# A change to a kernel

A Trainium2 kernel in raw Bass. Each change is traced through the code before it is run; then its result is given, and at the end why.

## The inputs

The reference program's inputs, by name, type and shape:

~~~text
L0_attn_Z_in: float32 [4, 256, 256]
L0_attn_A_l: float32 [32, 32]
L0_attn_r_l: float32 [1]
L0_attn_B_l: float32 [32, 32]
L0_attn_C_l: float32 [32, 32]
L0_ffn_rn_pre1: float32 [256]
L0_ffn_rn_pre2: float32 [256]
L0_ffn_rn_post1: float32 [256]
L0_ffn_rn_post2: float32 [256]
L0_ffn_rn_post: float32 [256]
L0_ffn_w_gate: float32 [256, 1024]
L0_ffn_w_up: float32 [256, 1024]
L0_ffn_w_down: float32 [1024, 256]
L0_ffn_router_w: float32 [256, 8]
L0_ffn_router_scale: float32 [256]
L0_ffn_per_expert_scale: float32 [8]
L0_ffn_we_gate: float32 [8, 256, 128]
L0_ffn_we_up: float32 [8, 256, 128]
L0_ffn_we_down: float32 [8, 128, 256]
L1_attn_w_dkv: float32 [128, 256]
L1_attn_w_q: float32 [256, 256]
L1_attn_w_uk: float32 [256, 128]
L1_attn_w_uv: float32 [256, 128]
L1_attn_w_o: float32 [256, 256]
L1_ffn_wg: float32 [256, 8]
L1_ffn_w1: float32 [8, 128, 256]
L1_ffn_w2: float32 [8, 256, 128]
~~~

## The kernel

This version passes the check below. Parts that the changes do not touch are left out, as marked.

~~~python
from collections import namedtuple
from contextlib import ExitStack
import concourse.bass as bass
from concourse import mybir
F32 = mybir.dt.float32
F32R = mybir.dt.float32r
U32 = mybir.dt.uint32
ALU = mybir.AluOpType
ACT = mybir.ActivationFunctionType
AX = mybir.AxisListType
P = 128
D = 256
# ... lines 13 to 15 left out
BLK = BT * P
KC = D // P
E = 8
J0 = 8
U0 = J0 + E
U1 = E
LN_EPS = 1e-5
RMS_EPS = 1e-6
# ... lines 24 to 30 left out
STAGES = ["ffn0", "attn0", "ffn0", "ffn1", "attn1", "ffn1"]
WA = 2 * D + 2 * P + D + D + 2 * D
# ... lines 33 to 35 left out
Stage = namedtuple("Stage", "s kind p k before after d0 d1")
FAR = 3.0e38
NA = 3
N_SETUP = 8
def program(nc, x_in, w0, w1, wr, pre, posts, att0, r0, ident_in, cap_in, iota_in, wa, sel_in, bias_in, out,
            stages=STAGES):
    with ExitStack() as ctx:
        def sb(name, shape, dt=F32):
            return ctx.enter_context(nc.sbuf_tensor(name, shape, dt))
        def sem(name):
            return ctx.enter_context(nc.semaphore(name))
        ps = ctx.enter_context(nc.psum_tensor("ps", [P, 8, 512], F32))
# ... lines 48 to 65 left out
        act32 = sb("act32", [P, 2, BLK])
        ah = sb("ah", [P, NA, BLK], F32R)
        al = sb("al", [P, NA, BLK], F32R)
# ... lines 69 to 81 left out
        lgt = small[0:E, :]
# ... lines 83 to 102 left out
        att = act32[:, :, :].rearrange("p s (c d) -> p s c d", c=2)
        with ExitStack() as first:
            def sb0(name, shape, dt=F32R):
                return first.enter_context(nc.sbuf_tensor(name, shape, dt))
            w0u_h = sb0("w0u_h", [P, U0, KC, 2, P])
            w0u_l = sb0("w0u_l", [P, U0, KC, 2, P])
            w0d_h = sb0("w0d_h", [P, U0, D])
            w0d_l = sb0("w0d_l", [P, U0, D])
        wa_h = sb("wa_h", [P, WA], F32R)
        wa_l = sb("wa_l", [P, WA], F32R)
        sel = sb("sel", [P, 4, 4, P], F32R)
        bias = sb("bias", [P, 3 * P])
# ... lines 115 to 118 left out
        kh, kl = ah, al
# ... lines 120 to 124 left out
        wa_raw = va[:, :, :, :].rearrange("p t h s -> p (t h s)")[:, 0:WA]
        sel_raw = pbt[:, :, :, :].rearrange("p g j q -> p (g j q)")[:, 0:16 * P]
        ot = [b[:, :, :].rearrange("p s (g q) -> p (s g) q", q=SEQ) for b in (gel, act32)]
# ... lines 128 to 144 left out
        zs_s = sem("ln_scale")
# ... lines 146 to 153 left out
        al_s = sem("act_lo_ready")
# ... lines 155 to 157 left out
        ah1_s = sem("hidden1_hi_ready")
        al1_s = sem("hidden1_lo_ready")
        down1_s = sem("down1_ready")
        lgt_ps_s = sem("logits_t_in_psum")
        lgt_s = sem("logits_t_ready")
# ... lines 163 to 167 left out
        msq_s = sem("moe_squares")
        csq_s = sem("sum_squares")
        rms_e_s = sem("rms_eps_added")
        rd_s = sem("dense_rms_ready")
        rm_s = sem("moe_rms_ready")
        rc_s = sem("sum_rms_ready")
# ... lines 174 to 178 left out
        a0_set = sem("attn0_setup")
        pt_ps_s = sem("attn0_bc_in_psum")
        mt_ps_s = sem("attn0_mt_in_psum")
        mt_s = sem("attn0_mt")
        px_s = sem("attn0_px")
        sc_ps_s = sem("attn0_scores_in_psum")
        att_s = sem("attn0_relu")
        attz_s = sem("attn0_corner")
# ... lines 187 to 193 stand in the diff
        qh_s = sem("q_hi")
        ql_s = sem("q_lo")
        c_ps = sem("ckv_in_psum")
        ch_s = sem("ckv_hi")
        cl_s = sem("ckv_lo")
        k_ps = sem("k_in_psum")
        kh_s = sem("k_hi")
        kl_s = sem("k_lo")
# ... lines 202 to 214 left out
        ob_ps = sem("out_back_in_psum")
# ... lines 216 to 223 left out
        plan, blocks = [], {"ffn0": 0, "ffn1": 0, "attn0": 0, "attn1": 0}
        for s, kind in enumerate(stages):
            plan.append(Stage(s, kind, 2 * s, blocks[kind] * (2 if kind == "attn0" else 1),
                              stages[s - 1] if s else None, stages[s + 1] if s + 1 < len(stages) else None,
                              blocks["ffn0"], blocks["ffn1"]))
            blocks[kind] += 2
        f0, norms = blocks["ffn0"], 2 * len(stages)
        routed = {}
        for st in plan:
            if st.kind.startswith("ffn"):
                for b in range(2):
                    routed[st.kind, st.k + b] = len(routed)
        def zt_count(p):
            return sum(1 for st in plan if st.kind != "attn0" for b in range(2) if st.p + b <= p)
        def units(st, b, kind):
# ... lines 239 to 245 stand in the diff
        @block.sync
        def _(sp):
            for b in range(2):
                sp.dma_start(x[:, BT * b:BT * (b + 1), :],
                             x_in[BLK * b:BLK * (b + 1), :].rearrange("(t p) d -> p t d", p=P)).then_inc(x_in_s, 16)
            sp.dma_start(pre_c[:, :, :], pre).then_inc(const_s, 16)
            for u in range(U0 + U1):
                if u >= NST:
                    sp.wait_ge(w_lo, u - NST + 1)
                src, n = (w0[u], 3 * D) if u < U0 else (w1[u - U0], 2 * D)
                sp.dma_start(stage[:, u % NST, 0:n], src).then_inc(stage_s[u % NST], 16)
            if "attn1" in stages:
# ... lines 258 to 265 stand in the diff
                             x[:, BT * b:BT * (b + 1), :]).then_inc(out_s, 16)
            sp.wait_ge(out_s, 32)
        @block.gpsimd
        def _(pool):
            nc.gpsimd.memset(half[:, :], -0.5).then_inc(setup_pool, 1)
            pool.wait_ge(setup_pool, 1)
            state = {"rms": 0}
            def ln_scale(p):
                if p >= norms:
                    return
                kind = stages[p // 2]
                if kind == "ffn0":
                    mul, add = 1.0 + RMS_EPS, RMS_EPS * LN_EPS
                else:
                    mul, add = 1.0, LN_EPS
                pool.wait_ge(mv_s, p + 1)
                if p:
                    pool.wait_ge(zs_s, p)
                nc.gpsimd.tensor_scalar(zs_e[:, :], mv[:, :, 1], mul, add, ALU.mult, ALU.add).then_inc(zse_s, 1)
                pool.wait_ge(zse_s, p + 1)
                if p:
                    pool.wait_ge(z_s, p)
                nc.gpsimd.tensor_tensor(zs[:, :], zs_e[:, :], half[:, :], ALU.pow).then_inc(zs_s, 1)
            def rms(i, squares, ready, fb, mul, add):
                pool.wait_ge(squares, fb + 1)
                nc.gpsimd.tensor_scalar(ssq_e[:, i, :], ssq[:, i, :], mul, add, ALU.mult, ALU.add).then_inc(rms_e_s, 1)
# ... lines 292 to 317 stand in the diff
            def split3(o, lh, ll, rh, rl, start, stop, **kw):
                pe.matmul(o, lh, rh, start=start, stop=False, **kw)
                pe.matmul(o, ll, rh, start=False, stop=False, **kw)
                return pe.matmul(o, lh, rl, start=False, stop=stop, **kw)
            def transposes(p):
                pe.wait_ge(z_s, p + 1)
                if p == 0:
                    pe.wait_ge(const_s, 16 * N_SETUP)
# ... lines 326 to 330 left out
            def logits_t(which, bank, first):
                if first:
                    pe.wait_ge(wr_split, 1)
                for kc in range(KC):
                    mm = split3(ps[:, bank, :], wr_h[:, which, kc, :], wr_l[:, which, kc, :],
                                zh[:, kc, :], zl[:, kc, :], kc == 0, kc == KC - 1)
                mm.then_inc(lgt_ps_s, 1)
            def logits(bank, n):
                pe.wait_ge(lgt_s, n + 1)
                for t in range(BT):
                    mm = pe.transpose(ps[:, bank, t * E:(t + 1) * E], lgt[:, t * P:(t + 1) * P], ident[0:E, 0:E])
                mm.then_inc(lg_ps_s, 1)
            def left_downs(st, b):
                if before(st, b) == "ffn0":
                    for i in (LAG, 1):
                        down0(units(st, b, "ffn0") - i)
                if before(st, b) == "ffn1":
                    for i in (LAG, 1):
                        down1(units(st, b, "ffn1") - i)
            def block_start(st, b):
# ... lines 351 to 357 stand in the diff
                pe.wait_ge(zh_s, zt_count(p))
                pe.wait_ge(zl_s, zt_count(p))
            def ffn0(st):
                k = st.k
                for b in range(2):
                    for c in range(U0):
                        n, fb = U0 * (k + b) + c, k + b
                        if c == 0:
                            if before(st, b) != "attn0":
# ... lines 367 to 378 left out
                        if c == 1:
                            if before(st, b) == "attn0":
                                for i in range(2):
                                    pe.wait_ge(x_s[i], st.s)
                            elif fb:
                                pe.wait_ge(acc_s, E * fb - 1)
                            logits_t(0, 6, fb == 0)
                        if c == 3:
                            logits(6, routed["ffn0", fb])
                        if c >= LAG:
                            down0(n - LAG)
            def down0(n):
                fb, c = divmod(n, U0)
                pe.wait_ge(ah_s, n + 1)
                pe.wait_ge(al_s, n + 1)
                if c == 0 and fb:
                    pe.wait_ge(acc_s, E * fb)
                if c == J0:
                    pe.wait_ge(tk, TK * routed["ffn0", fb] + 1)
# ... lines 398 to 402 left out
                for t in range(BT):
                    o = ps[:, base + t // 2, (t % 2) * D:(t % 2 + 1) * D]
                    start = (c == 0 and t % 2 == 0) if c < J0 else True
                    mm = split3(o, ah[:, n % NA, t * P:(t + 1) * P], al[:, n % NA, t * P:(t + 1) * P],
                                w0d_h[:, c, :], w0d_l[:, c, :], start, c >= J0 - 1, skip_group_check=c < J0)
                mm.then_inc(down_s, 1)
            def ffn1(st):
                k = st.k
                for b in range(2):
                    for c in range(U1):
                        n, fb = U1 * (k + b) + c, k + b
                        last_out = before(st, b) == "attn1"
                        if c == 0:
# ... lines 416 to 420 left out
                            if before(st, b) == "ffn0":
                                pe.wait_ge(prod_s, U0 * f0)
                            if fb:
                                pe.wait_ge(tk, TK * routed["ffn1", fb - 1] + 1)
                            logits_t(1, 3, not f0)
                            if last_out:
                                out_turn(3, 0)
                                out_turn(3, 1)
                        if c == 1 and last_out:
                            out_project(3, 0)
                            out_project(3, 1)
                        if fb == 0:
# ... lines 433 to 439 stand in the diff
                        mm.then_inc(h1_s, 1)
                        if c == 1:
                            logits(3, routed["ffn1", fb])
                        if c >= LAG:
                            down1(n - LAG)
            def down1(n):
                c, slot = n % U1, (U0 * f0 + n) % NA
                pe.wait_ge(al1_s, n + 1)
                if f0 or n >= 2:
                    pe.wait_ge(acc_s, E * f0 + n - 1)
                if "attn1" in stages and n == U1 * 2:
                    pe.wait_ge(yt_s, 8)
                for t in range(BT):
                    mm = split3(ps[:, 6 - 2 * (n % 2) + t // 2, (t % 2) * D:(t % 2 + 1) * D],
                                ah[:, slot, t * P:(t + 1) * P], al[:, slot, t * P:(t + 1) * P],
                                w1_h[:, c, D:], w1_l[:, c, D:], True, True)
                mm.then_inc(down1_s, 1)
            def attn1(st):
                p = st.p
                for b in range(2):
                    block_start(st, b)
# ... lines 461 to 467 stand in the diff
                            w = W_Q + kc * D + m * P
                            mm = split3(ps[:, 2 + m, :], wa_h[:, w:w + P], wa_l[:, w:w + P], zh[:, kc, :], zl[:, kc, :],
                                        kc == 0, kc == KC - 1)
                        mm.then_inc(q_ps, 1)
                        if b:
                            for t in range(2):
                                (out_project if m else out_turn)(1, t)
                    if b == 0 and st.before == "ffn1":
                        pe.wait_ge(acc_s, E * f0 + U1 * st.d1)
                    for kc in range(KC):
                        w = W_C + kc * P
                        mm = split3(ps[:, 4, :], wa_h[:, w:w + P], wa_l[:, w:w + P], zh[:, kc, :], zl[:, kc, :],
# ... lines 480 to 487 left out
                    for m in range(2):
                        w = W_K + m * P
                        split3(ps[:, 5 + m, :], wa_h[:, w:w + P], wa_l[:, w:w + P], ch[:, :], cl[:, :], True, True)\
                            .then_inc(k_ps, 1)
                    for t in range(BT):
                        mm = split3(ps[:, 7 * (1 - t // 2), (t % 2) * D:(t % 2 + 1) * D], ch[:, t * P:(t + 1) * P],
                                    cl[:, t * P:(t + 1) * P], wa_h[:, W_V:W_V + D], wa_l[:, W_V:W_V + D], True, True)
# ... lines 495 to 500 left out
                    for hb in range(2 * HEADS):
                        hd = 2 * HEADS * b + hb
                        scores(hd)
                        if hb >= 2:
                            probs_turn(hd - 2)
                        if hb % 4 == 3 and hb >= 7:
                            pv(hd // 4 - 1)
                        if hb >= HEADS + 4 and (hb - HEADS - 4) % 2 == 0:
                            t, i = divmod((hb - HEADS - 4) // 2, 3)
# ... lines 510 to 513 left out
                if st.after != "ffn1":
# ... lines 515 to 517 left out
            def stack(b, s):
# ... lines 519 to 534 left out
                pe.matmul(ps[:, 1 + s % 4, :], sel[:, 2 * half, pair, :], hi[:, m, :], start=True, stop=False)
                pe.matmul(ps[:, 1 + s % 4, :], sel[:, 2 * half + 1, pair, :], lo[:, m, :], start=False, stop=True)\
# ... lines 537 to 570 left out
            def out_back(n, t):
# ... lines 572 to 574 left out
                elif t:
# ... lines 576 to 581 left out
                mm.then_inc(ob_ps, 1)
# ... lines 583 to 588 left out
            def out_project(n, t):
                pe.wait_ge(oth_s, 2 * n + t + 1)
                pe.wait_ge(otl_s, 2 * n + t + 1)
                for kc in range(KC):
                    w = W_O + kc * D
                    mm = split3(ps[:, out_bank(n, t), 0:D], oth[:, t, kc, :], otl[:, t, kc, :],
                                wa_h[:, w:w + D], wa_l[:, w:w + D], kc == 0, kc == KC - 1)
                mm.then_inc(y_ps, 1)
            def attn0(st):
# ... lines 598 to 601 left out
                pe.wait_ge(prod_s, U0 * st.d0)
                pe.matmul(ps[0:SA, 7, 0:SA], a0[:, 2 * SA:3 * SA], a0[:, SA:2 * SA], start=True, stop=True)\
                  .then_inc(pt_ps_s, 1)
                for b in range(2):
# ... lines 606 to 626 left out
                    if b:
                        pe.wait_ge(x_s[0], st.s + 1)
                        if st.after:
# ... lines 630 to 639 left out
            for st in plan:
                {"ffn0": ffn0, "ffn1": ffn1, "attn0": attn0, "attn1": attn1}[st.kind](st)
            last = st._replace(before=st.kind, d0=f0, d1=blocks["ffn1"])
            left_downs(last, 0)
        @block.scalar
        def _(act):
            def weights_hi(u):
                act.wait_ge(stage_s[u % NST], 16 * (u // NST + 1))
                raw = stage[:, u % NST, :]
                if u < U0:
                    if u == 0:
                        act.wait_ge(const_s, 16 * N_SETUP)
                    for kc in range(KC):
                        nc.scalar.activation(w0u_h[:, u, kc, :, :], raw[:, kc * D:(kc + 1) * D], ACT.Copy,
                                             scale=pre_c[:, int(u >= J0), kc:kc + 1])
                    nc.scalar.activation(w0d_h[:, u, :], raw[:, 2 * D:3 * D], ACT.Copy).then_inc(w_hi, 1)
                else:
                    nc.scalar.activation(w1_h[:, u - U0, :], raw[:, 0:2 * D], ACT.Copy).then_inc(w_hi, 1)
            def z_hi(p):
                act.wait_ge(zt_s, zt_count(p))
                for kc in range(KC):
                    a = nc.scalar.activation(zh[:, kc, :], ps[:, kc, :], ACT.Copy)
                a.then_inc(zh_s, 1)
            def squares(i, src, wait, before, done, fb):
                act.wait_ge(*wait)
                if before[1]:
                    act.wait_ge(*before)
# ... lines 667 to 672 stand in the diff
            def gelu(n):
                act.wait_ge(gu_s, n + 1)
                if n >= 2:
                    act.wait_ge(prod_s, n - 1)
                nc.scalar.activation(gel[:, n % 2, :], ps[:, 2 * (n % 2), :], ACT.Gelu_apprx_tanh).then_inc(gelu_s, 1)
            def act_hi(n):
                act.wait_ge(prod_s, n + 1)
                if n >= NA:
                    act.wait_ge(down_s, n - NA + 1)
                nc.scalar.activation(ah[:, n % NA, :], act32[:, n % 2, :], ACT.Copy).then_inc(ah_s, 1)
            def moe_squares(fb):
                squares(1, lambda t: macc[:, t, :], (acc_s, E * (fb + 1)), (dsq_s, fb + 1), msq_s, fb)
            def sum_squares(fb):
                squares(2, lambda t: comb[:, t, :], (comb_s, fb + 1), (msq_s, fb + 1), csq_s, fb)
            def left_hi(st, b):
                if before(st, b) == "ffn0":
                    act_hi(units(st, b, "ffn0") - 1)
            def ffn0(st):
                p, k = st.p, st.k
                for b in range(2):
                    for c in range(U0):
                        n, fb = U0 * (k + b) + c, k + b
                        if c == 0 and before(st, b) != "attn0":
                            left_hi(st, b)
                            z_hi(p + b)
                        if fb == 0 and c + 2 < U0:
                            weights_hi(c + 2)
                        if fb == 1 and c < U1:
# ... lines 701 to 706 stand in the diff
                        if before(st, b) == "ffn0" and c == 4:
                            sum_squares(fb - 1)
                        if c == 6:
                            exps(routed["ffn0", fb])
                        if c == J0 + 1:
                            squares(0, lambda t: ps[:, 4 + t // 2, (t % 2) * D:(t % 2 + 1) * D],
                                    (down_s, U0 * fb + J0), (csq_s, fb), dsq_s, fb)
                if st.after is None:
                    act_hi(U0 * (k + 2) - 1)
                    moe_squares(k + 1)
                    sum_squares(k + 1)
            def ffn1(st):
                p, k = st.p, st.k
                for b in range(2):
                    for c in range(U1):
                        n, fb = U1 * (k + b) + c, k + b
                        if c == 0:
                            left_hi(st, b)
                            z_hi(p + b)
# ... lines 726 to 734 stand in the diff
                        if before(st, b) == "ffn0" and c == 1:
                            moe_squares(f0 - 1)
# ... lines 737 to 744 stand in the diff
                    z_hi(p + b)
                    for m in range(2):
                        act.wait_ge(q_ps, 2 * b + m + 1)
                        nc.scalar.activation(qh[:, m, :], ps[:, 2 + m, :], ACT.Copy, scale=-(HD ** -0.5))\
                          .then_inc(qh_s, 1)
                        if b and m == 0:
                            out_hi(1, 0)
                            out_hi(1, 1)
                    act.wait_ge(c_ps, b + 1)
                    nc.scalar.activation(ch[:, :], ps[:, 4, :], ACT.Copy).then_inc(ch_s, 1)
                    for m in range(2):
                        act.wait_ge(k_ps, 2 * b + m + 1)
                        nc.scalar.activation(kh[:, m, :], ps[:, 5 + m, :], ACT.Copy).then_inc(kh_s, 1)
                    for s in range(0, HEADS, 2):
                        act.wait_ge(st_ps, HEADS * b + s + 1)
                        dst = (qs if s < HEADS // 2 else ks)[:, s % (HEADS // 2), :]
# ... lines 761 to 766 stand in the diff
                        nc.scalar.activation(pb[:, hd % 3, 0:P], ps[:, hd % 3, 0:P], ACT.Exp,
# ... lines 768 to 775 stand in the diff
                            out_hi(2 * b, 0)
                        if hb == HEADS + 13:
                            out_hi(2 * b, 1)
                    probs_t(2 * HEADS * (b + 1) - 1)
                    out_t(8 * (b + 1) - 1)
                if st.after != "ffn1":
                    out_hi(3, 0)
                    out_hi(3, 1)
            def probs_t(hd):
                act.wait_ge(t_ps, hd + 1)
                if hd >= 8:
                    act.wait_ge(pv_ps, hd // 4 - 1)
                nc.scalar.activation(pbt[:, hd // 4 % 2, hd % 4, :], ps[:, 3 + hd % 2, 0:3 * P], ACT.Copy)\
                  .then_inc(pta_s, 1)
            def out_t(g):
                act.wait_ge(pv_ps, g + 1)
                if g >= 8:
                    act.wait_ge(ob_ps, 2 * (g // 4 - 1))
                nc.scalar.activation(ot[g // 4 % 2][:, g % 4, :], ps[:, 5 + g % 2, 0:SEQ], ACT.Copy).then_inc(ot_s, 1)
            def out_hi(n, t):
                act.wait_ge(o2_ps, 2 * n + t + 1)
                nc.scalar.activation(oth[:, t, :, :].rearrange("p c q -> p (c q)"), ps[:, out_bank(n, t), 0:D], ACT.Copy)\
                  .then_inc(oth_s, 1)
            def attn0(st):
                k = st.k
                left_hi(st, 0)
                for b in range(2):
                    for i in range(2):
# ... lines 804 to 807 left out
                        elif i == 0:
                            act.wait_ge(prod_s, U0 * st.d0)
                        nc.scalar.activation(mt[:, i, :, :], ps[:, i, :], ACT.Copy).then_inc(mt_s, 1)
                    if b == 0:
                        moe_squares(st.d0 - 1)
                    for i in range(2):
                        n = k + 2 * b + i
                        act.wait_ge(sc_ps_s, n + 1)
                        if n == k:
                            act.wait_ge(al_s, U0 * st.d0)
                        nc.scalar.activation(att[:, i, :, :], ps[:, 4 + i, :], ACT.Relu).then_inc(att_s, 1)
                    if b == 0:
                        sum_squares(st.d0 - 1)
                if st.after:
# ... lines 822 to 829 left out
            if "ffn0" in stages:
                weights_hi(0)
                weights_hi(1)
            for st in plan:
                {"ffn0": ffn0, "ffn1": ffn1, "attn0": attn0, "attn1": attn1}[st.kind](st)
        @block.vector
        def _(dve):
# ... lines 837 to 839 left out
            def weights_lo(u):
                dve.wait_ge(w_hi, u + 1)
                raw = stage[:, u % NST, :]
                if u < U0:
                    for kc in range(KC):
                        V.scalar_tensor_tensor(w0u_l[:, u, kc, :, :].rearrange("p g m -> p (g m)"), raw[:, kc * D:(kc + 1) * D],
                                               pre_c[:, int(u >= J0), kc:kc + 1],
                                               w0u_h[:, u, kc, :, :].rearrange("p g m -> p (g m)").bitcast(F32),
                                               ALU.mult, ALU.subtract)
                    V.tensor_tensor(w0d_l[:, u, :], raw[:, 2 * D:3 * D], w0d_h[:, u, :].bitcast(F32),
                                    ALU.subtract).then_inc(w_lo, 1)
                else:
                    V.tensor_tensor(w1_l[:, u - U0, :], raw[:, 0:2 * D], w1_h[:, u - U0, :].bitcast(F32),
                                    ALU.subtract).then_inc(w_lo, 1)
            def router_weights():
# ... lines 855 to 864 left out
                V.tensor_tensor(wr_l[:, :, :, 0:E], wr_raw[:, :, :, :], wr_h[:, :, :, 0:E].bitcast(F32),
                                ALU.subtract).then_inc(wr_split, 1)
# ... lines 867 to 881 left out
            def normalise(p):
                b = p % 2
                dve.wait_ge(zs_s, p + 1)
                if p >= 2:
                    st = plan[p // 2 - 1]
                    if st.kind == "attn0":
                        dve.wait_ge(sc_ps_s, st.k + 2 * b + 2)
                        dve.wait_ge(xz_s, st.k + 2 * b + 2)
                    else:
                        dve.wait_ge(zt_s, zt_count(p - 2))
                for t in range(BT):
                    i = V.tensor_scalar(z2[:, b, t, :], x[:, BT * b + t, :], mv[:, t, 0:1], zs[:, t:t + 1],
                                        ALU.subtract, ALU.mult)
                i.then_inc(z_s, 1)
            def z_lo(p):
                dve.wait_ge(zh_s, zt_count(p))
# ... lines 898 to 906 stand in the diff
            def tdone():
                dve.wait_ge(tk, steps["tk"])
            def shift_logits(n, bank, top):
                dve.wait_ge(lg_ps_s, n + 1)
                tstep(V.tensor_copy(lg[:, :, :].rearrange("p t e -> p (t e)"), ps[:, bank, 0:BT * E]))
                tdone()
                for t in range(BT):
                    i = V.max(mx[:, t, :], lg[:, t, :])
                tstep(i)
                tdone()
                V.tensor_tensor(lsh[:, :, :], lg[:, :, :], mx[:, :, 0:1].broadcast_to([P, BT, E]),
                                ALU.subtract).then_inc(lsh_s, 1)
# ... lines 919 to 930 left out
            def expert_weights(n, kind, slot):
# ... lines 932 to 942 left out
                if kind == "ffn0":
                    pes = post_b[:, 3 * D:3 * D + E].rearrange("p (o e) -> p o e", o=1).broadcast_to([P, BT, E])
                    tstep(V.tensor_tensor(aff[:, slot, :, :], gs[:, :, :], pes, ALU.mult))
                else:
# ... lines 947 to 949 left out
                    V.tensor_tensor(gs1[:, :, :], gs1[:, :, :], gs[:, :, :], ALU.subtract).then_inc(step, 1)
                    dve.wait_ge(step, 2 + KC + 2 * steps["f1"])
                    tstep(V.tensor_tensor(aff[:, slot, :, :], gs1[:, :, :], selm[:, :, :], ALU.mult))
                assert steps["tk"] == TK * (n + 1)
            def accumulate(ready, count, total, e, base, slot, n_tk):
# ... lines 955 to 959 left out
                for t in range(BT):
                    o = ps[:, base + t // 2, (t % 2) * D:(t % 2 + 1) * D]
                    a = aff[:, slot, t, e:e + 1]
# ... lines 963 to 967 left out
            def acc0(n):
                fb, c = divmod(n, U0)
# ... lines 970 to 974 left out
                accumulate(down_s, n + 1, E * fb + e, e, 6 if e % 2 == 0 else 4, fb % 2,
                           TK * (routed["ffn0", fb] + 1))
            def product(n):
                dve.wait_ge(gelu_s, n + 1)
                if n >= 2:
                    dve.wait_ge(ah_s, n - 1)
                    dve.wait_ge(al_s, n - 1)
                V.tensor_tensor(act32[:, n % 2, :], gel[:, n % 2, :], ps[:, 2 * (n % 2) + 1, :], ALU.mult)\
                 .then_inc(prod_s, 1)
            def act_lo(n):
                dve.wait_ge(ah_s, n + 1)
                if n >= NA:
                    dve.wait_ge(down_s, n - NA + 1)
                V.tensor_tensor(al[:, n % NA, :], act32[:, n % 2, :], ah[:, n % NA, :].bitcast(F32), ALU.subtract)\
                 .then_inc(al_s, 1)
# ... lines 990 to 997 left out
            def moe_norm(fb):
                dve.wait_ge(rm_s, fb + 1)
# ... lines 1000 to 1008 left out
            def finish0(fb, b):
                dve.wait_ge(rc_s, fb + 1)
# ... lines 1011 to 1018 left out
            def x_count(fb):
                return [st.s for st in plan if st.kind == "ffn0" and st.k == fb // 2 * 2][0] + 1
            def left_lo(st, b):
                if before(st, b) == "ffn0":
                    act_lo(units(st, b, "ffn0") - 1)
                left_acc(st, b, 3)
            def left_acc(st, b, i):
                if before(st, b) == "ffn0":
                    acc0(units(st, b, "ffn0") - i)
                if before(st, b) == "ffn1":
                    acc1(units(st, b, "ffn1") - i)
# ... lines 1030 to 1032 left out
            def ffn0(st):
                p, k = st.p, st.k
                for b in range(2):
                    for c in range(U0):
                        n, fb = U0 * (k + b) + c, k + b
                        if c == 0 and before(st, b) != "attn0":
                            left_lo(st, b)
                            z_lo(p + b)
                        if fb == 0 and c + 2 < U0:
                            weights_lo(c + 2)
                        if fb == 1 and c < U1:
                            weights_lo(U0 + c)
                        if c:
                            act_lo(n - 1)
                        if c < 2 and before(st, b) == "ffn0":
                            left_acc(st, b, 2 - c)
# ... lines 1049 to 1056 stand in the diff
                            expert_weights(routed["ffn0", fb], "ffn0", fb % 2)
                        if c == J0 + 2:
                            dense_norm(fb)
                        if b and c == 4:
                            moe_norm(fb - 1)
                        if b and c == 6:
                            finish0(fb - 1, 0)
                        if c == 12 or c == 13:
                            prepare(p + b + 1, c - 12)
                if st.after is None:
                    last = U0 * (k + 2)
# ... lines 1068 to 1072 left out
            def ffn1(st):
                p, k = st.p, st.k
                for b in range(2):
                    for c in range(U1):
                        n, fb = U1 * (k + b) + c, k + b
                        after_ffn0, after_attn1 = (before(st, b) == kind for kind in ("ffn0", "attn1"))
                        if c == 0:
                            left_lo(st, b)
                            if after_attn1:
# ... lines 1082 to 1088 stand in the diff
                        if c < 2:
                            left_acc(st, b, 2 - c)
                        if c == 3 and after_ffn0:
# ... lines 1092 to 1103 stand in the diff
                        if c == 1:
# ... lines 1105 to 1113 stand in the diff
                    for i in (3, 2, 1):
                        acc1(U1 * (k + 2) - i)
            def stage_of(fb):
                return [st.s for st in plan if st.kind == "ffn1" and st.k == fb // 2 * 2][0]
            def acc1(n):
                fb, e = divmod(n, U1)
                b = fb % 2
                if e == 0 and fb:
                    dve.wait_ge(x_s[1 - b], stage_of(fb - 1) + 1)
                elif e == 0 and f0:
                    dve.wait_ge(mn_s, f0)
                accumulate(down1_s, n + 1, E * f0 + n, e, 6 - 2 * (n % 2), b, TK * (routed["ffn1", fb] + 1))
                if e == E - 1:
                    dve.wait_ge(acc_s, E * f0 + n + 1)
                    xb = x[:, BT * b:BT * (b + 1), :]
                    V.scalar_tensor_tensor(xb, macc[:, :, :], 0.5, xb, ALU.mult, ALU.add).then_inc(x_s[b], 1)
            def attn1(st):
                p = st.p
                for b in range(2):
# ... lines 1133 to 1137 left out
                    for m in range(2):
                        dve.wait_ge(qh_s, 2 * b + m + 1)
                        V.scalar_tensor_tensor(ql[:, m, :], ps[:, 2 + m, :], -(HD ** -0.5), qh[:, m, :].bitcast(F32),
                                               ALU.mult, ALU.subtract).then_inc(ql_s, 1)
# ... lines 1142 to 1147 left out
                        else:
                            left_acc(st, b, 2 - m)
                    dve.wait_ge(ch_s, b + 1)
                    V.tensor_tensor(cl[:, :], ps[:, 4, :], ch[:, :].bitcast(F32), ALU.subtract).then_inc(cl_s, 1)
                    for s in (1, 3):
                        stack_out(b, s)
                    for m in range(2):
                        dve.wait_ge(kh_s, 2 * b + m + 1)
# ... lines 1156 to 1161 stand in the diff
                    i.then_inc(v_s, 1)
                    for s in range(5, HEADS, 2):
# ... lines 1164 to 1172 stand in the diff
                            t, i = divmod((hb - HEADS - 4) // 2, 3)
                            if i == 2:
                                out_add(p, 2 * b, t)
                            else:
                                (out_norm, out_lo)[i](2 * b, t)
                    for i in (3, 2):
                        probs_t(2 * HEADS * (b + 1) - i)
                if st.after != "ffn1":
# ... lines 1181 to 1184 left out
                    for t in range(2):
                        out_add(p, 3, t)
            def stack_out(b, s):
                dve.wait_ge(st_ps, HEADS * b + s + 1)
                V.tensor_copy((qs if s < HEADS // 2 else ks)[:, s % (HEADS // 2), :], ps[:, 1 + s % 4, :])\
                 .then_inc(std_s, 1)
            def bias_min(hd):
                dve.wait_ge(s_ps, hd + 1)
# ... lines 1193 to 1199 stand in the diff
                                               nmin[:, hd % 4, c:c + 1])
                i.then_inc(sm_s, 1)
            def probs_t(hd):
                dve.wait_ge(t_ps, hd + 1)
                if hd >= 8:
                    dve.wait_ge(pv_ps, hd // 4 - 1)
                V.tensor_copy(pbt[:, hd // 4 % 2, hd % 4, :], ps[:, 3 + hd % 2, 0:3 * P]).then_inc(ptd_s, 1)
            def out_norm(n, t):
                c = 2 * n + t + 1
                dve.wait_ge(ob_ps, c)
# ... lines 1210 to 1217 left out
            def out_lo(n, t):
                dve.wait_ge(oth_s, 2 * n + t + 1)
                V.tensor_tensor(otl[:, t, :, :].rearrange("p c q -> p (c q)"), ps[:, out_bank(n, t), 0:D],
                                oth[:, t, :, :].rearrange("p c q -> p (c q)").bitcast(F32), ALU.subtract)\
# ... lines 1222 to 1237 left out
            def attn0(st):
# ... lines 1239 to 1244 left out
                for b in range(2):
# ... lines 1246 to 1261 left out
                    elif st.after:
# ... lines 1263 to 1276 left out
            if "attn0" in stages:
# ... lines 1278 to 1280 left out
            for st in plan:
                if st.kind == "ffn0" and st.k == 0:
                    weights_lo(0)
                    weights_lo(1)
                {"ffn0": ffn0, "ffn1": ffn1, "attn0": attn0, "attn1": attn1}[st.kind](st)
def kernel(**inputs):
# ... lines 1287 to 1296 left out
    w0 = np.concatenate([np.concatenate([dense, moe]).reshape(U0, P, 2 * D), down], axis=2)
# ... lines 1298 to 1308 left out
    sel = np.zeros((P, 4, 4, P), np.float32)
    for pair in range(4):
        for e in range(2):
            for r in range(HD):
                for part, kinds in enumerate(((0, 2), (1, 2), (0, 3))):
                    for kind in kinds:
                        sel[(2 * pair + e) * HD + r, kind, pair, STEP * e + HD * part + r] = 1.0
    q, j = np.arange(SEQ)[:, None], np.arange(SEQ)[None, :]
    far = np.where(j <= q, 0.0625 * (q - j), FAR).astype(np.float32)
    bias = np.concatenate([far[:P, :P], far[P:, :]], axis=1)
    arrays = {
        "x": a["L0_attn_Z_in"].reshape(TOKENS, D), "w0": w0, "w1": w1, "wr": wr, "pre": pre, "posts": posts,
        "att0": att0, "r0": a["L0_attn_r_l"], "ident": np.eye(P, dtype=np.float32), "cap": cap,
        "iota": np.tile(np.arange(E, dtype=np.float32), BT), "wa": wa, "sel": sel, "bias": bias,
# ... lines 1323 to 1325 left out
    args = [nc.dram_tensor(f"in_{k}_dram", v.shape, mybir.dt.from_np(v.dtype), kind="ExternalInput").ap()
            for k, v in arrays.items()]
    out = nc.dram_tensor("out_dram", (TOKENS, D), F32, kind="ExternalOutput").ap()
# ... lines 1329 to 1331 left out
~~~

## The check

Each version is built for the chip and then run in the instruction-level simulator with its race detector on. The run must end, and the outputs must be finite and agree with the reference within bounds. A version can fail by a data race, a semaphore race, a deadlock, NaN or inf, wrong values, a read of memory that it has not written, or a refusal by the build. The simulator fills memory that was never written with NaN and refuses most reads of bytes that still belong to an earlier tile. The race detector takes semaphore waits and drains, with what follows from them, as order. Queue order serves between TensorE's matmuls and transposes, except in the row-tile case below; on another engine it does not order a compute instruction's write after an earlier compute instruction's read, whatever the distance. It also counts as data races, when nothing orders them, two engines on one PSUM bank and 32-partition quadrant, reads included; two matmuls from different row tiles of one tiling mode into one bank and quadrant; and two Pool instructions in which different Q7 cores both read or both write the same 16 partitions, the cores being counted from each operand's start partition. A wait on an engine's compute instruction covers its earlier compute instructions. Most reads of SBUF or PSUM bytes last written under another tensor's name are refused, padding included.

## Change 1, to the kernel above

~~~diff
--- before.py
+++ after.py
@@ -187,7 +187,9 @@
         xz_s = sem("attn0_xz")
         o0_s = sem("attn0_out_in_psum")
         upd_s = sem("attn0_updated")
-        wa_s = sem("attn1_consts_loaded")
+        wa_s = sem("attn1_weights_loaded")
+        sel_in_s = sem("attn1_consts_loaded")
+        sel_s = sem("attn1_selectors")
         wah_s = sem("attn1_weights_hi")
         wal_s = sem("attn1_weights_lo")
         q_ps = sem("q_in_psum")
@@ -239,7 +241,10 @@
             return {"ffn0": U0, "ffn1": U1}[kind] * ({"ffn0": st.d0, "ffn1": st.d1}[kind] + b * (st.kind == kind))
         def before(st, b):
             return st.kind if b else st.before
+        def prepare_at(st, b):
+            return 6 if b == 0 else 4
         last_ffn0 = max(st.s for st in plan if st.kind == "ffn0")
+        WL = 4
         TK = 11
         def out_bank(n, t):
             return 5 if t and n % 2 else 7
@@ -258,8 +263,8 @@
                 for b in range(2):
                     sp.wait_ge(x_s[b], last_ffn0 + 1)
                 sp.dma_start(wa_raw, wa).then_inc(wa_s, 16)
-                sp.dma_start(sel_raw, sel_in.rearrange("p a b c -> p (a b c)")).then_inc(wa_s, 16)
-                sp.dma_start(bias[:, :], bias_in).then_inc(wa_s, 16)
+                sp.dma_start(sel_raw, sel_in.rearrange("p a b c -> p (a b c)")).then_inc(sel_in_s, 16)
+                sp.dma_start(bias[:, :], bias_in).then_inc(sel_in_s, 16)
             for b in range(2):
                 sp.wait_ge(x_s[b], len(stages))
                 sp.dma_start(out[BLK * b:BLK * (b + 1), :].rearrange("(t p) d -> p t d", p=P),
@@ -292,26 +297,48 @@
                 state["rms"] += 1
                 pool.wait_ge(rms_e_s, state["rms"])
                 nc.gpsimd.tensor_tensor(rinv[:, i, :], ssq_e[:, i, :], half[:, :], ALU.pow).then_inc(ready, 1)
+            def moe_rms(fb):
+                rms(1, msq_s, rm_s, fb, 1.0 / D, RMS_EPS)
+            def sum_rms(fb):
+                rms(2, csq_s, rc_s, fb, 4.0 / D, 4.0 * RMS_EPS)
+            def hidden_lo(st, b):
+                for c in range(U1):
+                    n = U1 * (st.k + b) + c
+                    slot = (U0 * f0 + n) % NA
+                    pool.wait_ge(ah1_s, n + 1)
+                    if n >= NA:
+                        pool.wait_ge(down1_s, n - NA + 1)
+                    nc.gpsimd.tensor_tensor(al[:, slot, :], act32[:, n % 2, :], ah[:, slot, :].bitcast(F32),
+                                            ALU.subtract).then_inc(al1_s, 1)
+                    if before(st, b) == "ffn0" and c == 1:
+                        moe_rms(f0 - 1)
+                    if before(st, b) == "ffn0" and c == 4:
+                        sum_rms(f0 - 1)
+                    if c == prepare_at(st, b):
+                        ln_scale(st.p + b + 1)
+                    if st.k + b == 1 and c >= U1 - WL and "attn1" in stages:
+                        i = c - (U1 - WL)
+                        cols = slice(i * WA // WL, (i + 1) * WA // WL)
+                        if i == 0:
+                            pool.wait_ge(wah_s, 1)
+                        nc.gpsimd.tensor_tensor(wa_l[:, cols], wa_raw[:, cols], wa_h[:, cols].bitcast(F32),
+                                                ALU.subtract).then_inc(wal_s, 1)
             ln_scale(0)
             for st in plan:
                 for b in range(2):
                     if st.kind == "ffn0":
                         rms(0, dsq_s, rd_s, st.k + b, 1.0 / D, RMS_EPS)
-                    ln_scale(st.p + b + 1)
-                    if st.kind == "ffn0":
-                        rms(1, msq_s, rm_s, st.k + b, 1.0 / D, RMS_EPS)
-                        rms(2, csq_s, rc_s, st.k + b, 4.0 / D, 4.0 * RMS_EPS)
-                    if st.kind == "ffn1" and st.k == 0 and b == 0 and "attn1" in stages:
-                        pool.wait_ge(wa_s, 48)
-                        nc.gpsimd.tensor_copy(sel[:, :, :, :].rearrange("p a b c -> p (a b c)"), sel_raw)\
-                          .then_inc(wal_s, 1)
+                    if st.kind == "ffn1":
+                        hidden_lo(st, b)
+                    else:
+                        ln_scale(st.p + b + 1)
+                    if st.kind == "ffn0" and not (b and st.after == "ffn1"):
+                        moe_rms(st.k + b)
+                        sum_rms(st.k + b)
                 if st.kind == "ffn1" and st.k == 0 and "attn1" in stages:
-                    pool.wait_ge(wah_s, 1)
-                    nc.gpsimd.tensor_tensor(wa_l[:, :], wa_raw, wa_h[:, :].bitcast(F32), ALU.subtract)\
-                      .then_inc(wal_s, 1)
-                    pool.wait_ge(wal_s, 2)
+                    pool.wait_ge(wal_s, WL)
                     nc.gpsimd.memset(va[:, :, :, :], 0.0).then_inc(wal_s, 1)
-                    pool.wait_ge(wal_s, 3)
+                    pool.wait_ge(wal_s, WL + 1)
                     nc.gpsimd.memset(va[:, :, :, HD:HD + 1], 1.0).then_inc(wal_s, 1)
         @block.tensor
         def _(pe):
@@ -351,7 +378,7 @@
                 if before(st, b) == "ffn0":
                     pe.wait_ge(prod_s, units(st, b, "ffn0") - 1)
                 if before(st, b) == "ffn1":
-                    pe.wait_ge(al1_s, units(st, b, "ffn1"))
+                    pe.wait_ge(ah1_s, units(st, b, "ffn1"))
                 transposes(st.p + b)
                 left_downs(st, b)
             def split_ready(p):
@@ -433,7 +460,7 @@
                             pe.wait_ge(w_hi, U0 + c + 1)
                             pe.wait_ge(w_lo, U0 + c + 1)
                         if n >= 3:
-                            pe.wait_ge(al1_s, n - 2)
+                            pe.wait_ge(ah1_s, n - 2)
                         for kc in range(KC):
                             mm = split3(ps[:, n % 3, :], w1_h[:, c, kc * P:(kc + 1) * P], w1_l[:, c, kc * P:(kc + 1) * P],
                                         zh[:, kc, :], zl[:, kc, :], kc == 0, kc == KC - 1)
@@ -461,7 +488,8 @@
                     if b:
                         out_back(1, 0)
                         out_back(1, 1)
-                    pe.wait_ge(wal_s, 4)
+                    pe.wait_ge(wal_s, WL)
+                    pe.wait_ge(sel_s, 1)
                     split_ready(p + b)
                     for m in range(2):
                         for kc in range(KC):
@@ -667,6 +695,9 @@
                 for t in range(BT):
                     a = nc.scalar.activation(sq[:, t, :], src(t), ACT.Square, accum_out=ssq[:, i, t:t + 1])
                 a.then_inc(done, 1)
+            def logits_t_out(n, bank):
+                act.wait_ge(lgt_ps_s, n + 1)
+                nc.scalar.activation(lgt, ps[0:E, bank, :], ACT.Copy).then_inc(lgt_s, 1)
             def exps(n):
                 act.wait_ge(lsh_s, n + 1)
                 nc.scalar.activation(lex[:, :, :], lsh[:, :, :], ACT.Exp).then_inc(lex_s, 1)
@@ -701,6 +732,8 @@
                             weights_hi(U0 + c)
                         if c:
                             act_hi(n - 1)
+                        if c == 2:
+                            logits_t_out(routed["ffn0", fb], 6)
                         gelu(n)
                         if before(st, b) == "ffn0" and c == 2:
                             moe_squares(fb - 1)
@@ -726,9 +759,17 @@
                             if before(st, b) == "attn1":
                                 out_hi(3, 0)
                                 out_hi(3, 1)
+                            logits_t_out(routed["ffn1", fb], 3)
                         act.wait_ge(h1_s, n + 1)
                         if n >= NA:
                             act.wait_ge(down1_s, n - NA + 1)
+                        if n >= 2:
+                            act.wait_ge(al1_s, n - 1)
+                        elif n == 0 and f0:
+                            act.wait_ge(al_s, U0 * f0)
+                        if c == 0 and before(st, b) == "attn1":
+                            act.wait_ge(ob_ps, 8)
+                        nc.scalar.activation(act32[:, n % 2, :], ps[:, n % 3, :], ACT.Relu)
                         nc.scalar.activation(ah[:, (U0 * f0 + n) % NA, :], ps[:, n % 3, :], ACT.Relu).then_inc(ah1_s, 1)
                         if c == 2:
                             exps(routed["ffn1", fb])
@@ -737,8 +778,12 @@
                         if before(st, b) == "ffn0" and c == 3:
                             sum_squares(f0 - 1)
                         if fb == 1 and c == 2 and "attn1" in stages:
-                            act.wait_ge(wa_s, 48)
+                            act.wait_ge(wa_s, 16)
                             nc.scalar.activation(wa_h[:, :], wa_raw, ACT.Copy).then_inc(wah_s, 1)
+                        if fb == 1 and c == 4 and "attn1" in stages:
+                            act.wait_ge(sel_in_s, 32)
+                            nc.scalar.activation(sel[:, :, :, :].rearrange("p a b c -> p (a b c)"), sel_raw,
+                                                 ACT.Copy).then_inc(sel_s, 1)
             def attn1(st):
                 p = st.p
                 for b in range(2):
@@ -761,6 +806,8 @@
                         nc.scalar.activation(dst, ps[:, 1 + s % 4, :], ACT.Copy).then_inc(sta_s, 1)
                     for hb in range(2 * HEADS):
                         hd = 2 * HEADS * b + hb
+                        if hb % 4 == 2 and hb >= 6:
+                            probs_t(hd - 3)
                         act.wait_ge(sm_s, hd + 1)
                         if hd >= 3:
                             act.wait_ge(t_ps, hd - 2)
@@ -768,8 +815,6 @@
                                              bias=nmin[:, hd % 4, 0:1], scale=-1.0)
                         nc.scalar.activation(pb[:, hd % 3, P:3 * P], ps[:, hd % 3, P:3 * P], ACT.Exp,
                                              bias=nmin[:, hd % 4, 1:2], scale=-1.0).then_inc(exp_s, 1)
-                        if hb % 4 == 2 and hb >= 6:
-                            probs_t(hd - 3)
                         if hb % 4 == 3 and hb >= 7:
                             out_t(hd // 4 - 1)
                         if hb == HEADS + 7:
@@ -898,9 +943,6 @@
                 for kc in range(KC):
                     i = V.tensor_tensor(zl[:, kc, :], ps[:, kc, :], zh[:, kc, :].bitcast(F32), ALU.subtract)
                 i.then_inc(zl_s, 1)
-            def logits_t_out(n, bank):
-                dve.wait_ge(lgt_ps_s, n + 1)
-                V.tensor_copy(lgt, ps[0:E, bank, :]).then_inc(lgt_s, 1)
             def tstep(i):
                 i.then_inc(tk, 1)
                 steps["tk"] += 1
@@ -1049,8 +1091,6 @@
                         if c >= 3:
                             acc0(n - 3)
                         product(n)
-                        if c == 2:
-                            logits_t_out(routed["ffn0", fb], 6)
                         if c == 4:
                             shift_logits(routed["ffn0", fb], 6, 2)
                         if c == 7:
@@ -1082,7 +1122,6 @@
                                 out_norm(3, 0)
                                 out_norm(3, 1)
                             z_lo(p + b)
-                            logits_t_out(routed["ffn1", fb], 3)
                             if after_attn1:
                                 out_lo(3, 0)
                                 out_lo(3, 1)
@@ -1092,12 +1131,6 @@
                             moe_norm(f0 - 1)
                         if c >= 3:
                             acc1(n - 3)
-                        slot = (U0 * f0 + n) % NA
-                        dve.wait_ge(ah1_s, n + 1)
-                        if n >= NA:
-                            dve.wait_ge(down1_s, n - NA + 1)
-                        V.scalar_tensor_tensor(al[:, slot, :], ps[:, n % 3, :], 0.0, ah[:, slot, :].bitcast(F32),
-                                               ALU.max, ALU.subtract).then_inc(al1_s, 1)
                         if c == 1 and after_attn1:
                             out_add(st.p - 2, 3, 0)
                             out_add(st.p - 2, 3, 1)
@@ -1105,9 +1138,9 @@
                             shift_logits(routed["ffn1", fb], 3, 4)
                         if c == 2:
                             expert_weights(routed["ffn1", fb], "ffn1", fb % 2)
-                        if c == 5 and after_ffn0:
+                        if c == 6 and after_ffn0:
                             finish0(f0 - 1, 1)
-                        first = 6 if b == 0 else 4
+                        first = prepare_at(st, b)
                         if c == first or c == first + 1:
                             prepare(p + b + 1, c - first)
                 if st.after is None:
@@ -1156,6 +1189,7 @@
                         V.tensor_tensor(kl[:, m, :], ps[:, 5 + m, :], kh[:, m, :].bitcast(F32), ALU.subtract)\
                          .then_inc(kl_s, 1)
                     dve.wait_ge(v_ps, b + 1)
+                    dve.wait_ge(wal_s, WL + 2)
                     for t in range(BT):
                         v = ps[:, 7 * (1 - t // 2), (t % 2) * D:(t % 2 + 1) * D].rearrange("p (h d) -> p h d", d=HD)
                         i = V.tensor_copy(va[:, t, :, 0:HD], v)
@@ -1164,9 +1198,9 @@
                         stack_out(b, s)
                     for hb in range(2 * HEADS):
                         hd = 2 * HEADS * b + hb
-                        bias_min(hd)
                         if hb >= 3 and (hd - 3) % 4 != 3:
                             probs_t(hd - 3)
+                        bias_min(hd)
                         if hb == 6 or hb == 10:
                             prepare(p + b + 1, hb // 8)
                         if hb >= HEADS + 4 and hb % 2:
@@ -1193,7 +1227,7 @@
                 if hd >= 4:
                     dve.wait_ge(exp_s, hd - 3)
                 if hd == 0:
-                    dve.wait_ge(wa_s, 48)
+                    dve.wait_ge(sel_in_s, 32)
                 for c, (lo, hi) in enumerate(((0, P), (P, 3 * P))):
                     s = ps[:, hd % 3, lo:hi]
                     i = V.tensor_tensor_reduce(s, s, bias[:, lo:hi], 1.0, FAR, ALU.add, ALU.min,
~~~

### Trace

1. Hunks in order.
- Semaphores: `wa_s` now counts only the weights; `sel_in_s` and `sel_s` are new.
- `prepare_at` and `WL = 4` are added.
- SP: the selector and bias DMAs increment `sel_in_s`.
- Pool: `hidden_lo` computes `al` from `act32` and `ah`; the MoE and sum RMS steps of the last ffn0 block move into it; `wa_l` is made in 4 pieces; the sel copy is gone.
- PE: `block_start` and the hidden matmuls wait on `ah1_s`; attn1 waits `wal_s >= 4` and `sel_s >= 1`.
- ACT: `logits_t_out` arrives (banks 6 and 3, `lgt`); ffn1 adds a Relu into `act32`; the wa wait becomes 16; a sel copy is added; `probs_t` goes before the exps.
- DVE: `logits_t_out` and the `al` block are removed; `finish0` moves from c 5 to 6; a wait `wal_s >= 6` precedes `va`; `probs_t` goes before `bias_min`; the bias wait is on `sel_in_s`.

2. DMA counts. `wa_s` has one DMA, so 16 means all of it landed. `sel_in_s` has two, and both waiters ask for 32, the full sum. The Trainium skill's DMA page warns that partial counts mix when DMAs share a semaphore; 32 of 32 leaves no partial reading. Closed.

3. Operands. Pool reads `act32` and `ah` and writes `al`, all SBUF, so the ban on Pool touching PSUM is not met. All start at partition 0, so each Q7 core keeps its own 16 partitions. The ACT Relu goes PSUM to SBUF. WA = 512+256+256+256+512 = 1792, and pieces of 448 cover it exactly. Closed.

4. `act32` in the first ffn1. Here f0 = 4 and U0 = 16. At n=0 ACT waits `al_s >= 64`, meaning `act_lo(63)` is done. Both slots are then free, and DVE had itself waited for `ah_s`, which covers ACT's own reads in `act_hi`. n=1 inherits that. At n=2 the wait is `al1_s >= 1`, Pool's read of slot 0; at n=15, `al1_s >= 14`, unit 13's read of slot 1. Pool waits `ah1_s >= n+1`; that increment sits on the second activation and covers the first. RAW and WAR both close.

5. `act32` as `ot[1]` in attn1. Could `out_t(4)` overwrite it while Pool still reads unit 15? `out_t` waits `pv_ps`; PE reaches `pv` only after `left_downs` ran `down1(15)`, which waits `al1_s >= 16`. Closed. In the other direction, ffn1 with k=2 starts at n=16 and waits `ob_ps >= 8`: four blocks of two `out_back` calls make 8, the last read of either `ot`. `out_back` lies earlier on PE or in parts left out, and no printed wait of it depends on ACT's n=16 Relu. Closed.

6. `ah`/`al` slots. n=0 uses slot 64 % 3 = 1, last read by `down0(61)`. PE issues `left_downs` before the `h1_s` matmul, and ACT waits `h1_s`; Pool follows through `ah1_s`. For n>=3 both wait `down1_s >= n-2`. At n=16 slots 0 and 1 held `kh`, `kl`; PE's stack reads precede `h1_s` 17. ACT rewriting `ah` under a Pool read: `down1_s >= n-2` implies PE saw `al1_s >= n-2`. Closed. The value is relu(h) minus its rounded half, as before.

7. PSUM under the weakened PE waits. Bank n%3 has only ACT as reader now; `ah1_s >= n-2` frees unit n-3. The old `al1_s` also covered earlier DVE work. Which accesses needed that? Bank 3 is read by DVE in `shift_logits`, and attn1's q writes bank 3 for m=1. `down1(15)` waits `acc_s >= 32+14`, an accumulation that follows `shift_logits` on DVE. Bank 4 has its own `acc_s` wait of 48. Banks 0 and 1 are covered by `split_ready`. The down banks keep their `acc_s` waits: n=0 needs 31, freeing bank 6 from e=6; n=1 needs 32, freeing bank 4. Closed.

8. `logits_t_out` on ACT. In ffn0, PE writes bank 6 at c=1 after `acc_s >= E*fb-1`, so only e=7, in banks 4 and 5, can still be read by DVE. ACT reads at c=2, PE transposes after `lgt_s`, DVE reads after `lg_ps_s`. In ffn1 bank 3 follows the same order. `lgt` is rewritten only after `lgt_ps_s >= n+1`, and PE read the previous `lgt` before that matmul. Other uses of `small` are in lines left out.

9. Could ACT block there? In ffn0, DVE reaches count E*fb-1 in `left_acc` at c=0, before `product(0)`, needing `left_downs`. After attn1, ACT does `z_hi`, `out_hi(3,*)`, then the copy; PE does `logits_t`, then `out_turn`, and DVE does `out_norm` before `z_lo`. PE's logits need `zl`, whose chain does not need `out_hi`. No cycle.

10. Pool order in ffn1, b=0, after ffn0. At c=1 `moe_rms(3)` waits `msq_s` 4, given by ACT at its c=1 after `acc_s` 32, which DVE reaches at its c=1. ACT's c=2 needs only `al1_s` 1. At c=4 `sum_rms(3)` waits `csq_s` from ACT c=3, which needs `comb_s` from DVE's `moe_norm` at c=3, fed by `rm_s`. DVE `finish0` at c=6 uses `rc_s`. At c=6 `ln_scale(p+1)` waits `mv_s` from `prepare` at DVE c=6 or 7. DVE c=7 first runs `acc1(4)`, needing `down1(4)`, which needs `al1_s >= 5`, already given, and `acc_s` 35 from DVE c=5. PE's h1(6) needs `ah1_s` 4. If `prepare`'s second part waits `zs_s`, Pool c=6 needs ACT c=6, `down1_s` 4 and that `mv_s`. No cycle.

11. b=1: `ln_scale` at c=4 sits against `prepare` at DVE c=4 and 5; `acc1(10)` needs `al1_s` 11, given at Pool c=2. Then pieces i=0..3 wait `wah_s`, from ACT c=2 after `wa_s` 16, whose DMA waits for `x_s[1]` from `finish0` in b=0. Closed. In the last ffn1 `ln_scale(12)` returns, as norms = 12. The MoE and sum RMS calls for fb=3 are skipped in the ffn0 loop and made once here, so `state["rms"]` stays in step.

12. `va` and `sel`. The memset waits `wal_s >= 4`, all pieces read; `wah_s` covers ACT's read. The count ends at 6, and the fifth increment cannot precede the fourth, so PE's wait for 4 has one meaning. DVE waits 6 before writing `va`, which replaces PE's former cover for the memsets. `pbt` is overwritten only after `t_ps`, downstream of PE's `sel_s` wait, so ACT's read of `sel_raw` is finished.

13. attn1 reorder. ACT at hd=6 runs `probs_t(3)` first: `t_ps >= 4` comes from PE iteration 5 and needs `exp_s` 4, already issued. At hd=14, `probs_t(11)` needs `pv_ps` 1, from PE iteration 7. DVE at hd=3 runs `probs_t(0)`, needing the turn in PE iteration 2 and exp 0. Scores at PE iteration 2 need nothing from `bias_min(3)`. No cycle; banks 3 and 4 still change hands through PE.

14. Weighing. No printed line yields a fault. The riskiest new access is ACT's Relu into `act32`, shared with ffn0 and `ot[1]`; it closes on `act.wait_ge(al1_s, n - 1)`, `act.wait_ge(al_s, U0 * f0)` and `act.wait_ge(ob_ps, 8)`. The residual risk is an ordering through the removed DVE waits, or `small`, in lines left out. The forecast is a pass.

Verdict before the run: it passes the check (chance of passing: 77 in 100).

### Result

The version passed the check.

## Why change 1 passed

A near version deadlocked:

~~~text
DeadlockException: Deadlock detected!
simulate(): machine quiescent with 14 timeline(s) still parked — deadlock:
  Core 0: ACT waits for PL, PL waits for ACT.
  Core 0: ACT is stuck at I-4756 (Activation, kernel.py:764): hidden1_lo_ready (Sem126) is 0 and must be >= 1. PL I-204 (TensorTensor, kernel.py:307) would add 1, but comes 2 instructions after I-200, where PL is stuck; 31 more instructions would add to it.
  Core 0: PL is stuck at I-200 (TensorScalarPtr, kernel.py:296): sum_squares (Sem136) is 3 and must be >= 4. ACT I-4770 (
~~~

From that version to this one:

~~~diff
--- before.py
+++ after.py
@@ -298,4 +298,8 @@
                 pool.wait_ge(rms_e_s, state["rms"])
                 nc.gpsimd.tensor_tensor(rinv[:, i, :], ssq_e[:, i, :], half[:, :], ALU.pow).then_inc(ready, 1)
+            def moe_rms(fb):
+                rms(1, msq_s, rm_s, fb, 1.0 / D, RMS_EPS)
+            def sum_rms(fb):
+                rms(2, csq_s, rc_s, fb, 4.0 / D, 4.0 * RMS_EPS)
             def hidden_lo(st, b):
                 for c in range(U1):
@@ -307,4 +311,8 @@
                     nc.gpsimd.tensor_tensor(al[:, slot, :], act32[:, n % 2, :], ah[:, slot, :].bitcast(F32),
                                             ALU.subtract).then_inc(al1_s, 1)
+                    if before(st, b) == "ffn0" and c == 1:
+                        moe_rms(f0 - 1)
+                    if before(st, b) == "ffn0" and c == 4:
+                        sum_rms(f0 - 1)
                     if c == prepare_at(st, b):
                         ln_scale(st.p + b + 1)
@@ -325,7 +333,7 @@
                     else:
                         ln_scale(st.p + b + 1)
-                    if st.kind == "ffn0":
-                        rms(1, msq_s, rm_s, st.k + b, 1.0 / D, RMS_EPS)
-                        rms(2, csq_s, rc_s, st.k + b, 4.0 / D, 4.0 * RMS_EPS)
+                    if st.kind == "ffn0" and not (b and st.after == "ffn1"):
+                        moe_rms(st.k + b)
+                        sum_rms(st.k + b)
                 if st.kind == "ffn1" and st.k == 0 and "attn1" in stages:
                     pool.wait_ge(wal_s, WL)
@@ -1131,5 +1139,5 @@
                         if c == 2:
                             expert_weights(routed["ffn1", fb], "ffn1", fb % 2)
-                        if c == 5 and after_ffn0:
+                        if c == 6 and after_ffn0:
                             finish0(f0 - 1, 1)
                         first = prepare_at(st, b)
~~~

The easiest place to break is Pool's order in the first ffn1 block after ffn0. ACT at c = 2 waits `act.wait_ge(al1_s, n - 1)`, that is al1_s >= 1, and only at c = 3 issues `sum_squares(f0 - 1)`, the increment that brings csq_s to 4.

In the near version the ffn0 loop ran `rms(2, csq_s, rc_s, st.k + b, ...)` for fb = 3 before `hidden_lo`. Pool therefore waited for csq_s 4 before its first `al1_s` increment. The message shows both ends: ACT parked on hidden1_lo_ready at 0, Pool on sum_squares at 3. Pool had passed the msq_s wait, since ACT raises that at c = 1.

Here `not (b and st.after == "ffn1")` skips both RMS steps there, and `hidden_lo` issues them behind al1_s increments. `moe_rms(3)` follows unit 1, `sum_rms(3)` follows unit 4. ACT's c = 3 needs al1_s >= 2, given at Pool c = 1; `comb_s` needs DVE's `moe_norm(3)`, fed by `rm_s` after Pool c = 1.

The rule comes from the code: each engine's waits block in program order. The pass shows no deadlock in the simulator; no chip run is shown.

The trace in hindsight. The forecast was right. Step 10 decided it: it placed `moe_rms(3)` at Pool c = 1 and `sum_rms(3)` at c = 4, and noted that ACT's c = 2 needs al1_s 1. Recounted: 4 × 448 = 1792; down1(15) waits 32 + 14 = 46; `ob_ps` 8; wal_s ends at 4 + 2 = 6. Steps 5, 6, 8 and 9 rest partly on left-out lines: `out_back`, ffn1's first lines, `small`, and attn1's tail. The pass settles those doubts for the checker. The trace did not contrast the order with RMS steps placed before `hidden_lo`.

To carry over. When work moves to an engine that also serves an earlier stage's tail, check that its first new increment is not queued behind a wait whose source engine itself waits on that increment before it signals.
